# Start-up of the cross-attention loop reordered: first context chunk staged partly in the accumulator, first score unit split in two, head preparation interleaved with it

A Trainium2 kernel in raw Bass, reviewed for correctness before it was run.

## The reference

~~~python
import numpy as np
import jax
import jax.numpy as jnp
def _softmax(x, axis=-1):
    return jax.nn.softmax(x, axis=axis)
def _gelu(x):
    return jax.nn.gelu(x, approximate=True)
def _silu(x):
    return jax.nn.silu(x)
def _sigmoid(x):
    return jax.nn.sigmoid(x)
def _layernorm(x, axis=-1, eps=1e-05):
    m = jnp.mean(x, axis=axis, keepdims=True)
    v = jnp.var(x, axis=axis, keepdims=True)
    return (x - m) / jnp.sqrt(v + eps)
def _scatter_add(tgt, idx, src, axis=0):
    return tgt.at[idx].add(src)
def _segment_sum(src, seg, n):
    return jax.ops.segment_sum(src, seg, n)
kernel_name = 'mk_perceiver_d1_seqx_r4_b6d09a'
def setup_inputs(seed: int=0):
    np.random.seed(seed)
    _w = jnp.asarray
    def _rec_inputs():
        import jax
        import jax.numpy as jnp
        _rk = jax.random.key(seed)
        x = -0.0003929 + 0.9999 * jax.random.normal(jax.random.fold_in(_rk, 1), (1, 128, 512), jnp.float32)
        _lenS = 128 - jax.random.randint(jax.random.fold_in(_rk, 7), (1,), 0, max(1, 128 // 4) + 1, jnp.int32)
        _lenS2 = 12544 - jax.random.randint(jax.random.fold_in(_rk, 8), (1,), 0, max(1, 12544 // 4) + 1, jnp.int32)
        _ctx_2048P = jax.random.normal(jax.random.fold_in(_rk, 11), (1, 16, 512), jnp.float32)
        _ctx_2048c = jax.random.dirichlet(jax.random.fold_in(_rk, 511), 0.3 * jnp.ones((16,), jnp.float32), (1, 12544))
        _ctx_2048t = jnp.einsum('bsk,bkd->bsd', _ctx_2048c, _ctx_2048P)
        _ctx_2048t = _ctx_2048t * jax.lax.rsqrt(jnp.mean(jnp.square(_ctx_2048t)) + 1e-12) * 0.953939
        ctx_2048 = 2.81802e-05 + 1.00001 * (_ctx_2048t + 0.3 * jax.random.normal(jax.random.fold_in(_rk, 611), (1, 12544, 512), jnp.float32))
        return (x, ctx_2048)
    x, ctx_2048 = _rec_inputs()
    def _L0_xattn_setup():
        import jax, jax.numpy as jnp
        import numpy as np
        B, S, D = (8, 256, 512)
        H, HD = (16, 128)
        key = jax.random.key(seed)
        ks = jax.random.split(key, 6)
        fan_in = 1.0 / np.sqrt(D)
        return {'inputs_q': jax.random.normal(ks[0], (B, S, D), jnp.float32), 'inputs_kv': jax.random.normal(ks[1], (B, S, D), jnp.float32), 'Wq': jax.random.normal(ks[2], (D, H * HD), jnp.float32) * fan_in, 'Wk': jax.random.normal(ks[3], (D, H * HD), jnp.float32) * fan_in, 'Wv': jax.random.normal(ks[4], (D, H * HD), jnp.float32) * fan_in, 'Wo': jax.random.normal(ks[5], (H * HD, D), jnp.float32) * (1.0 / np.sqrt(H * HD))}
    _L0_xattn_all = _L0_xattn_setup()
    _L0_xattn_in = {k: v for k, v in _L0_xattn_all.items() if k in ('Wq', 'Wk', 'Wv', 'Wo')}
    del _L0_xattn_all
    def _L0_attn_setup():
        import jax, jax.numpy as jnp
        import numpy as np
        EPS = 1e-05
        CHUNK = 128
        def lightning_attn(q, k, v, ld, chunk=CHUNK):
            b, n, h, d = q.shape
            nc = n // chunk
            idx = jnp.arange(chunk)
            diff = idx[:, None] - idx[None, :]
            mask = diff >= 0
            D = jnp.exp(ld[:, None, None] * jnp.where(mask, diff, 0)) * mask
            q_decay = jnp.exp(ld[None, :] * (idx + 1)[:, None])
            k_decay = jnp.exp(ld[None, :] * (chunk - 1 - idx)[:, None])
            chunk_decay = jnp.exp(ld * chunk)
            qc = jnp.moveaxis(q.reshape(b, nc, chunk, h, d), 1, 0)
            kc = jnp.moveaxis(k.reshape(b, nc, chunk, h, d), 1, 0)
            vc = jnp.moveaxis(v.reshape(b, nc, chunk, h, d), 1, 0)
            def step(S, inp):
                qb, kb, vb = inp
                scores = jnp.einsum('bchd,bshd->bhcs', qb, kb) * D[None]
                o_intra = jnp.einsum('bhcs,bshd->bchd', scores, vb)
                o_inter = jnp.einsum('bchd,bhde->bche', qb, S) * q_decay[None, :, :, None]
                S_new = chunk_decay[None, :, None, None] * S + jnp.einsum('bshd,bshe->bhde', kb * k_decay[None, :, :, None], vb)
                return (S_new, o_intra + o_inter)
            S0 = jnp.zeros((b, h, d, d), dtype=q.dtype)
            S_final, oc = jax.lax.scan(step, S0, (qc, kc, vc))
            out = jnp.moveaxis(oc, 0, 1).reshape(b, n, h, d)
            return (out, S_final)
        def group_rmsnorm_fused_gate(o, gate, w, num_heads):
            b, n, d = o.shape
            hd = d // num_heads
            o = o * jax.nn.sigmoid(gate)
            og = o.reshape(b, n, num_heads, hd)
            og = og * jax.lax.rsqrt(jnp.mean(og * og, axis=-1, keepdims=True) + EPS)
            return og.reshape(b, n, d) * w
        key = jax.random.key(seed)
        ks = jax.random.split(key, 10)
        B, N, D, H = (2, 1024, 512, 16)
        HD = D // H
        s = 1.0 / np.sqrt(D)
        x = jax.random.normal(ks[0], (B, N, D), dtype=jnp.float32)
        log_decay = -jax.random.uniform(ks[1], (H,), dtype=jnp.float32, minval=0.01, maxval=1.0)
        Wq = jax.random.normal(ks[2], (D, D), dtype=jnp.float32) * s
        Wk = jax.random.normal(ks[3], (D, D), dtype=jnp.float32) * s
        Wv = jax.random.normal(ks[4], (D, D), dtype=jnp.float32) * s
        Wo = jax.random.normal(ks[5], (D, D), dtype=jnp.float32) * s
        Wg1 = jax.random.normal(ks[6], (D, HD), dtype=jnp.float32) * s
        Wg2 = jax.random.normal(ks[7], (HD, D), dtype=jnp.float32) / np.sqrt(HD)
        norm_w = jnp.ones((D,), dtype=jnp.float32)
        return {'x': x, 'log_decay': log_decay, 'Wq': Wq, 'Wk': Wk, 'Wv': Wv, 'Wo': Wo, 'Wg1': Wg1, 'Wg2': Wg2, 'norm_w': norm_w}
    _L0_attn_all = _L0_attn_setup()
    _L0_attn_in = {k: v for k, v in _L0_attn_all.items() if k in ('log_decay', 'Wq', 'Wk', 'Wv', 'Wo', 'Wg1', 'Wg2', 'norm_w')}
    del _L0_attn_all
    def _L0_ffn_setup():
        import jax, jax.numpy as jnp
        import numpy as np
        EPS = 1e-05
        def rms_norm(x):
            return x * jax.lax.rsqrt(jnp.mean(x * x, axis=-1, keepdims=True) + EPS)
        def act_quant(x):
            scale = 127.0 / jnp.clip(jnp.max(jnp.abs(x), axis=-1, keepdims=True), 1e-05)
            q = jnp.clip(jnp.round(x * scale), -128.0, 127.0) / scale
            return x + jax.lax.stop_gradient(q - x)
        def weight_quant(w):
            scale = 1.0 / jnp.clip(jnp.mean(jnp.abs(w)), 1e-05)
            q = jnp.clip(jnp.round(w * scale), -1.0, 1.0) / scale
            return w + jax.lax.stop_gradient(q - w)
        def bitlinear158(x, w, b):
            xq = act_quant(rms_norm(x))
            wq = weight_quant(w)
            return jnp.einsum('bsd,od->bso', xq, wq) + b
        def layer_norm(x, g, b):
            mu = jnp.mean(x, axis=-1, keepdims=True)
            var = jnp.mean((x - mu) ** 2, axis=-1, keepdims=True)
            return (x - mu) * jax.lax.rsqrt(var + EPS) * g + b
        key = jax.random.key(seed)
        ks = jax.random.split(key, 3)
        d, inner = (512, 2048)
        x = jax.random.normal(ks[0], (4, 512, d), dtype=jnp.float32)
        w1 = jax.random.normal(ks[1], (inner, d), dtype=jnp.float32) * 0.02
        b1 = jnp.zeros((inner,), jnp.float32)
        ln_g = jnp.ones((inner,), jnp.float32)
        ln_b = jnp.zeros((inner,), jnp.float32)
        w2 = jax.random.normal(ks[2], (d, inner), dtype=jnp.float32) * 0.02
        b2 = jnp.zeros((d,), jnp.float32)
        return {'x': x, 'w1': w1, 'b1': b1, 'ln_g': ln_g, 'ln_b': ln_b, 'w2': w2, 'b2': b2}
    _L0_ffn_all = _L0_ffn_setup()
    _L0_ffn_in = {k: v for k, v in _L0_ffn_all.items() if k in ('w1', 'b1', 'ln_g', 'ln_b', 'w2', 'b2')}
    del _L0_ffn_all
    return {'x': x, 'ctx_2048': ctx_2048, 'L0_xattn_Wq': _L0_xattn_in['Wq'], 'L0_xattn_Wk': _L0_xattn_in['Wk'], 'L0_xattn_Wv': _L0_xattn_in['Wv'], 'L0_xattn_Wo': _L0_xattn_in['Wo'], 'L0_attn_log_decay': _L0_attn_in['log_decay'], 'L0_attn_Wq': _L0_attn_in['Wq'], 'L0_attn_Wk': _L0_attn_in['Wk'], 'L0_attn_Wv': _L0_attn_in['Wv'], 'L0_attn_Wo': _L0_attn_in['Wo'], 'L0_attn_Wg1': _L0_attn_in['Wg1'], 'L0_attn_Wg2': _L0_attn_in['Wg2'], 'L0_attn_norm_w': _L0_attn_in['norm_w'], 'L0_ffn_w1': _L0_ffn_in['w1'], 'L0_ffn_b1': _L0_ffn_in['b1'], 'L0_ffn_ln_g': _L0_ffn_in['ln_g'], 'L0_ffn_ln_b': _L0_ffn_in['ln_b'], 'L0_ffn_w2': _L0_ffn_in['w2'], 'L0_ffn_b2': _L0_ffn_in['b2']}
def reference(x, ctx_2048, L0_xattn_Wq, L0_xattn_Wk, L0_xattn_Wv, L0_xattn_Wo, L0_attn_log_decay, L0_attn_Wq, L0_attn_Wk, L0_attn_Wv, L0_attn_Wo, L0_attn_Wg1, L0_attn_Wg2, L0_attn_norm_w, L0_ffn_w1, L0_ffn_b1, L0_ffn_ln_g, L0_ffn_ln_b, L0_ffn_w2, L0_ffn_b2):
    import jax
    import jax.numpy as jnp
    def _L0_xattn_ref(inputs_q, inputs_kv, Wq, Wk, Wv, Wo):
        import jax, jax.numpy as jnp
        import numpy as np
        B, S, D = (8, 256, 512)
        H, HD = (16, 128)
        b, sq, _ = inputs_q.shape
        skv = inputs_kv.shape[1]
        q = (inputs_q @ Wq).reshape(b, sq, H, HD) * (1.0 / np.sqrt(HD))
        k = (inputs_kv @ Wk).reshape(b, skv, H, HD)
        v = (inputs_kv @ Wv).reshape(b, skv, H, HD)
        scores = jnp.einsum('bqhd,bkhd->bhqk', q, k)
        attn = jax.nn.softmax(scores, axis=-1)
        ctx = jnp.einsum('bhqk,bkhd->bqhd', attn, v).reshape(b, sq, H * HD)
        return ctx @ Wo
    def _L0_attn_ref(x, log_decay, Wq, Wk, Wv, Wo, Wg1, Wg2, norm_w):
        import jax, jax.numpy as jnp
        import numpy as np
        EPS = 1e-05
        CHUNK = 128
        def lightning_attn(q, k, v, ld, chunk=CHUNK):
            b, n, h, d = q.shape
            nc = n // chunk
            idx = jnp.arange(chunk)
            diff = idx[:, None] - idx[None, :]
            mask = diff >= 0
            D = jnp.exp(ld[:, None, None] * jnp.where(mask, diff, 0)) * mask
            q_decay = jnp.exp(ld[None, :] * (idx + 1)[:, None])
            k_decay = jnp.exp(ld[None, :] * (chunk - 1 - idx)[:, None])
            chunk_decay = jnp.exp(ld * chunk)
            qc = jnp.moveaxis(q.reshape(b, nc, chunk, h, d), 1, 0)
            kc = jnp.moveaxis(k.reshape(b, nc, chunk, h, d), 1, 0)
            vc = jnp.moveaxis(v.reshape(b, nc, chunk, h, d), 1, 0)
            def step(S, inp):
                qb, kb, vb = inp
                scores = jnp.einsum('bchd,bshd->bhcs', qb, kb) * D[None]
                o_intra = jnp.einsum('bhcs,bshd->bchd', scores, vb)
                o_inter = jnp.einsum('bchd,bhde->bche', qb, S) * q_decay[None, :, :, None]
                S_new = chunk_decay[None, :, None, None] * S + jnp.einsum('bshd,bshe->bhde', kb * k_decay[None, :, :, None], vb)
                return (S_new, o_intra + o_inter)
            S0 = jnp.zeros((b, h, d, d), dtype=q.dtype)
            S_final, oc = jax.lax.scan(step, S0, (qc, kc, vc))
            out = jnp.moveaxis(oc, 0, 1).reshape(b, n, h, d)
            return (out, S_final)
        def group_rmsnorm_fused_gate(o, gate, w, num_heads):
            b, n, d = o.shape
            hd = d // num_heads
            o = o * jax.nn.sigmoid(gate)
            og = o.reshape(b, n, num_heads, hd)
            og = og * jax.lax.rsqrt(jnp.mean(og * og, axis=-1, keepdims=True) + EPS)
            return og.reshape(b, n, d) * w
        b, n, d = x.shape
        H = log_decay.shape[0]
        hd = d // H
        q = jax.nn.silu(jnp.einsum('bnd,de->bne', x, Wq).reshape(b, n, H, hd))
        k = jax.nn.silu(jnp.einsum('bnd,de->bne', x, Wk).reshape(b, n, H, hd))
        v = jax.nn.silu(jnp.einsum('bnd,de->bne', x, Wv).reshape(b, n, H, hd))
        o, _ = lightning_attn(q, k, v, log_decay)
        o = o.reshape(b, n, d)
        gate = jnp.einsum('bnk,kd->bnd', jnp.einsum('bnd,dk->bnk', x, Wg1), Wg2)
        o = group_rmsnorm_fused_gate(o, gate, norm_w, H)
        return jnp.einsum('bnd,de->bne', o, Wo)
    def _L0_ffn_ref(x, w1, b1, ln_g, ln_b, w2, b2):
        import jax, jax.numpy as jnp
        import numpy as np
        EPS = 1e-05
        def rms_norm(x):
            return x * jax.lax.rsqrt(jnp.mean(x * x, axis=-1, keepdims=True) + EPS)
        def act_quant(x):
            scale = 127.0 / jnp.clip(jnp.max(jnp.abs(x), axis=-1, keepdims=True), 1e-05)
            q = jnp.clip(jnp.round(x * scale), -128.0, 127.0) / scale
            return x + jax.lax.stop_gradient(q - x)
        def weight_quant(w):
            scale = 1.0 / jnp.clip(jnp.mean(jnp.abs(w)), 1e-05)
            q = jnp.clip(jnp.round(w * scale), -1.0, 1.0) / scale
            return w + jax.lax.stop_gradient(q - w)
        def bitlinear158(x, w, b):
            xq = act_quant(rms_norm(x))
            wq = weight_quant(w)
            return jnp.einsum('bsd,od->bso', xq, wq) + b
        def layer_norm(x, g, b):
            mu = jnp.mean(x, axis=-1, keepdims=True)
            var = jnp.mean((x - mu) ** 2, axis=-1, keepdims=True)
            return (x - mu) * jax.lax.rsqrt(var + EPS) * g + b
        h = jax.nn.silu(bitlinear158(x, w1, b1))
        h = jax.nn.gelu(h, approximate=False)
        h = layer_norm(h, ln_g, ln_b)
        return bitlinear158(h, w2, b2)
    x = x + _L0_xattn_ref(_layernorm(x, axis=-1), ctx_2048, L0_xattn_Wq, L0_xattn_Wk, L0_xattn_Wv, L0_xattn_Wo)
    x = x + _L0_attn_ref(_layernorm(x, axis=-1), L0_attn_log_decay, L0_attn_Wq, L0_attn_Wk, L0_attn_Wv, L0_attn_Wo, L0_attn_Wg1, L0_attn_Wg2, L0_attn_norm_w)
    x = x + _L0_ffn_ref(_layernorm(x, axis=-1), L0_ffn_w1, L0_ffn_b1, L0_ffn_ln_g, L0_ffn_ln_b, L0_ffn_w2, L0_ffn_b2)
    return x
_drawn_inputs = setup_inputs
def setup_inputs(seed=0):
    import zlib
    import numpy as np
    out = dict(_drawn_inputs(seed))
    spreads = {'L0_attn_norm_w': (1.0, 0.2),
     'L0_ffn_b1': (0.0, 0.1),
     'L0_ffn_ln_g': (1.0, 0.2),
     'L0_ffn_ln_b': (0.0, 0.1),
     'L0_ffn_b2': (0.0, 0.1)}
    factors = {}
    for name, (base, spread) in spreads.items():
        noise = np.random.default_rng([zlib.crc32(name.encode()), seed]).standard_normal(out[name].shape)
        drawn = base * np.exp(spread * noise) if base else spread * noise
        out[name] = jnp.asarray(drawn.astype(out[name].dtype))
    for name, factor in factors.items():
        out[name] = (out[name] * factor).astype(out[name].dtype)
    return out
~~~

## The kernel before

This version passed the check below.

Parts that the change does not touch are left out, as marked.

~~~python
from contextlib import ExitStack
import concourse.bass as bass
from concourse import mybir
P = 128
D = 512
KC = D // P
H = 16
HD = 128
SKV = 12544
CT = 7
CW = CT * P
NCH = SKV // CW
NU = NCH * H
PIECES = H
CHW = KC * CW + CT * D
PW = CHW // PIECES
QW = 4 * PW
F = 2048
AH = 16
AHD = D // AH
WP = 16
LAG = 2
PREP = 12
ABS0 = PREP
W0 = ABS0 + 2 * WP + 13
FIN = NU - H
EPS = 1e-5
CTX_SCALE = 4.0
Q_SCALE = 16.0
P_SCALE = 2.0 ** 15
EXP_SCALE = float(HD) ** -0.5 / (CTX_SCALE * Q_SCALE)
BIG = 1e30
MAGIC = 1.5 * 2.0 ** 23
ALU = mybir.AluOpType
ACT = mybir.ActivationFunctionType
# ... lines 36 to 38 left out
AX = mybir.AxisListType
ds = bass.ds
def perceiver_layer(nc, x_d, ctx_d, qk_d, vo_d, aw_d, wg1_d, wg2_d, w12_d, ld_d, normw_d, b1_d,
                    lng_d, lnb_d, b2_d, ident_d, diff_d, mask_d, out_d):
    es = ExitStack()
    with es:
        def sb(name, cols, dt=F32):
            return es.enter_context(nc.sbuf_tensor(name, [P, cols], dt))
        def pb(name, cols):
            return es.enter_context(nc.psum_tensor(name, [P, cols], F32))
        def sem(name):
            return es.enter_context(nc.semaphore(name))
        acc = sb("acc", H * D)
        qbuf = sb("qbuf", H * D)
        ctxbuf = sb("ctxbuf", 2 * CHW)
        raw = sb("raw", 2 * QW)
        prob = sb("prob", CW)
        pp = sb("pp", 2 * CW, F16)
# ... lines 57 to 73 left out
        alpha = sb("alpha", NU)
        mx = sb("mx", 4)
        rl = sb("rl", 1)
        wabs = sb("wabs", 2 * WP)
# ... lines 78 to 80 left out
        q16 = qbuf[:, :].bitcast(F16)
        c16 = ctxbuf[:, :].bitcast(F16)
        QLO = H * D
        CPAR = 2 * CHW
        CLO = CHW
        NAT = KC * CW
        ring_qk = tern[:, :].bitcast(F32)
        SL = 2 * D
        ring_vo = ctxbuf
        aw_q = ctxbuf[:, 4 * SL:4 * SL + KC * D]
        aw_k, aw_v, aw_o = (ctxbuf[:, CHW + n * KC * D:CHW + (n + 1) * KC * D] for n in range(3))
        decay = raw[:, 0:AH * P]
        b1b = qbuf[:, 0:F]
        lngb = qbuf[:, F:2 * F]
        lnbb = qbuf[:, 2 * F:3 * F]
        b2b = qbuf[:, 3 * F:3 * F + D]
        nwb = qbuf[:, 3 * F + D:3 * F + 2 * D]
        xt = x2
        un = sb("un", D)
        ut = sb("ut", D)
        ot = sb("ot", P)
        qt = sb("qt", HD)
        mhalf = sb("mhalf", AH)
        def slot(k, n=1):
            return acc[:, k * D:(k + n) * D]
        def h_rows_t(n):
            return prob[:, n * D // 2:(n + 1) * D // 2].bitcast(BF16) if n < 3 else raw[:, 0:D // 2].bitcast(BF16)
        ps_s = pb("ps_s", 1024)
        ps_t = pb("ps_t", 1024)
        ps_u = pb("ps_u", 512)
        ps_a = pb("ps_a", 512)
        ps_b = pb("ps_b", 512)
        ps_c = pb("ps_c", 512)
        def h_turned(n):
            return (ps_t, ps_s)[n // 2][:, (n % 2) * D:(n % 2) * D + D // 2].bitcast(BF16)
        in_x = sem("in_x")
        in_const = sem("in_const")
        in_qk = [sem(f"in_qk{k}") for k in range(4)]
        in_vo = [sem(f"in_vo{k}") for k in range(4)]
        in_ctx0 = [sem(f"in_ctx0{k}") for k in range(4)]
        in_ctx = sem("in_ctx")
        sp_step = sem("sp_step")
        in_pt = sem("in_pt")
        in_w = [sem(f"in_w{k}") for k in range(2)]
        in_wq = [sem(f"in_wq{k}") for k in range(2)]
        in_aw = sem("in_aw")
        in_aw2 = [sem(f"in_aw2{n}") for n in range(3)]
        in_bc = sem("in_bc")
        zeroed = sem("zeroed")
        dve = sem("dve")
        lnx = sem("lnx")
# ... lines 132 to 134 left out
        ytc = sem("ytc")
        q_mm = sem("q_mm")
        q_cp = sem("q_cp")
        qk_mm = sem("qk_mm")
        q_hi = sem("q_hi")
        q_lo = sem("q_lo")
        dec_p = sem("dec_p")
        dec_e = sem("dec_e")
        dec_m = sem("dec_m")
        ctx_hi = sem("ctx_hi")
        ctx_lo = sem("ctx_lo")
        s_done = sem("s_done")
        mx_done = sem("mx_done")
        nm_done = sem("nm_done")
# ... lines 149 to 153 left out
        l_done = sem("l_done")
        acc_done = sem("acc_done")
        w_abs = sem("w_abs")
        w_sum = sem("w_sum")
# ... lines 158 to 181 left out
        ap_mm = sem("ap_mm")
        f_sq = sem("f_sq")
        f_q = sem("f_q")
        f_tp = sem("f_tp")
        f_tc = sem("f_tc")
        h_mm = sem("h_mm")
        h_done = sem("h_done")
        h_exp = sem("h_exp")
        h_silu = sem("h_silu")
        h_gelu = sem("h_gelu")
        h_norm = sem("h_norm")
        h_sq = sem("h_sq")
        f2_q = sem("f2_q")
        f2_tp = sem("f2_tp")
        f2_tc = sem("f2_tc")
        f2_mm = sem("f2_mm")
        res = sem("res")
        stored = sem("stored")
        block = es.enter_context(nc.Block())
        @block.sync
        def _(sp):
            sp.dma_start(xin[:, :], x_d).then_inc(in_x, 16)
            sp.dma_start(ident[:, :], ident_d).then_inc(in_x, 16)
            for k in range(2):
                sp.dma_start(ring_qk[:, k * SL:(k + 1) * SL], qk_d[k]).then_inc(in_qk[k], 16)
            for k in range(2):
                sp.dma_start(raw[:, k * QW:(k + 1) * QW], ctx_d[k]).then_inc(in_ctx0[k], 16)
            for k in range(2, 4):
                sp.dma_start(ring_qk[:, k * SL:(k + 1) * SL], qk_d[k]).then_inc(in_qk[k], 16)
            for n in range(2, 4):
                sp.wait_ge(ctx_lo, 4 * (n - 1))
                sp.dma_start(raw[:, (n % 2) * QW:(n % 2 + 1) * QW], ctx_d[n]).then_inc(in_ctx0[n], 16)
            sp.dma_start(diff[:, :], diff_d).then_inc(in_const, 16)
            sp.dma_start(mask[:, :], mask_d).then_inc(in_const, 16)
            sp.dma_start(ld[:, :], ld_d.rearrange("(o n) -> o n", o=1).to_broadcast([P, AH])).then_inc(in_const, 16)
            sp.dma_start(wg1[:, :], wg1_d).then_inc(in_const, 16)
            sp.dma_start(wg2[0:AHD, :], wg2_d).then_inc(in_const, 16)
            for n in range(4, 6):
                sp.wait_ge(ctx_lo, 4 * (n - 1))
                if n > 4:
                    sp.wait_ge(in_ctx, 16)
                sp.dma_start(raw[:, (n % 2) * QW:(n % 2 + 1) * QW], ctx_d[n]).then_inc(in_ctx, 16)
            def prob_t(j, free=True):
                sp.wait_ge(lo_done, j + 1)
                sp.sem_inc(sp_step, 1)
                if free:
                    sp.wait_ge(u_done, j - 1)
                    sp.sem_inc(sp_step, 1)
                at = (j % 2) * 2 * CW
                sp.dma_start_transpose(pt[:, ds(at, 2 * CW)].rearrange("p (t q) -> p t q", q=P),
                                       pp[:, :]).then_inc(in_pt, 16)
            def load_ctx(i, k):
                sp.wait_ge(ctx_lo, i + PIECES + 1)
                sp.wait_ge(in_ctx, 4 * (i - 3) + 32)
                sp.dma_start(raw[:, k * QW:(k + 1) * QW], ctx_d[(i + 21) // 4]).then_inc(in_ctx, 16)
            prob_t(0, False)
            prob_t(1, False)
            for lo, hi in ((0, 7), (7, 11), (11, 25)):
                with sp.Fori(lo, hi) as g:
                    for k in range(8):
                        i = 8 * g + k
                        prob_t(i + LAG)
                        if k % 4 == 3:
                            load_ctx(i, k // 4)
                        if lo == 7:
                            n = i - (W0 - 1)
                            for q in range(2):
                                sp.wait_ge(in_w[q], 16 * (WP + 1))
                            sp.wait_ge(w_quant, n + (1 if k == 0 else 0))
                            sp.dma_start(wst[:, (k % 2) * D:(k % 2 + 1) * D], w12_d[n]).then_inc(in_wq[k % 2], 16)
            with sp.Fori(NU - 24, FIN) as i:
                prob_t(i + LAG)
            sp.wait_ge(u_done, FIN)
            for k in range(4):
                sp.dma_start(ring_vo[:, k * SL:(k + 1) * SL], vo_d[k]).then_inc(in_vo[k], 16)
            sp.dma_start(aw_q, aw_d[0]).then_inc(in_aw, 16)
            for i in range(FIN, FIN + LAG):
                prob_t(i + LAG)
            with sp.Fori(0, 3) as g:
                for k in range(4):
                    prob_t(4 * g + (FIN + 2 * LAG + k))
                    sp.wait_ge(out_mm, 4 * g + (k + 1))
                    sp.dma_start(ring_vo[:, k * SL:(k + 1) * SL], vo_d[4 * g + (k + 4)]).then_inc(in_vo[k], 16)
            sp.wait_ge(u_done, NU)
            for n, w in enumerate((aw_k, aw_v, aw_o)):
                sp.dma_start(w, aw_d[n + 1]).then_inc(in_aw2[n], 16)
            for dst, src, n in ((nwb, normw_d, D), (b1b, b1_d, F), (lngb, lng_d, F), (lnbb, lnb_d, F), (b2b, b2_d, D)):
                sp.dma_start(dst, src.rearrange("(o n) -> o n", o=1).to_broadcast([P, n])).then_inc(in_bc, 16)
            sp.wait_ge(res, 1)
            sp.dma_start(out_d, slot(15)).then_inc(stored, 16)
            sp.wait_ge(stored, 16)
        @block.gpsimd
        def _(pool):
            nc.gpsimd.memset(acc[:, :], 0.0).then_inc(acc_done, 1)
            nc.gpsimd.memset(nmax[:, 0:H], BIG).then_inc(zeroed, 1)
            nc.gpsimd.memset(mx[:, 1:2], 0.0).then_inc(q_lo, 1)
            nc.gpsimd.memset(lsum[:, 0:H], 0.0).then_inc(zeroed, 1)
            nc.gpsimd.memset(mhalf[:, :], -0.5).then_inc(zeroed, 1)
            pool.wait_ge(zeroed, 3)
            def rsqrt_guess(n, out, var, w):
                pool.wait_ge(lnx, n)
                nc.gpsimd.tensor_tensor(out, var, mhalf[:, 0:w], ALU.pow).then_inc(lna, 1)
            rsqrt_guess(1, st[:, 9:10], st[:, 8:9], 1)
            pool.wait_ge(w_sum, 1)
            nc.gpsimd.partition_all_reduce(wsc[:, 2:4], wsc[:, 0:2], P, bass.bass_isa.ReduceOp.add).then_inc(w_all, 1)
            rsqrt_guess(2, st[:, 9:10], st[:, 8:9], 1)
            rsqrt_guess(3, ms[:, 2 * AH:3 * AH], ms[:, AH:2 * AH], AH)
            for n in range(4, 8):
                k = 9 if n % 2 == 0 else 13
                rsqrt_guess(n, st[:, k:k + 1], st[:, k - 1:k], 1)
        @block.scalar
        def _(act):
            for k in range(2):
                act.dma_start(wst[:, k * D:(k + 1) * D], w12_d[k]).then_inc(in_w[k], 16)
            act.wait_ge(ytp, 1)
            nc.scalar.activation(xt[:, :], ps_t[:, 0:D], ACT.Copy).then_inc(ytc, 1)
            def q_copy(h):
                act.wait_ge(q_mm, h + 1)
                nc.scalar.activation(qt[:, :], ps_a[:, 0:HD], ACT.Copy).then_inc(q_cp, 1)
            def q_hi_part(h, k, load):
                act.wait_ge(qk_mm, h + 1)
                nc.scalar.activation(q16[:, ds(h * D, D)], ps_b[:, :], ACT.Copy, scale=Q_SCALE).then_inc(q_hi, 1)
                if load:
                    act.dma_start(ring_qk[:, k * SL:(k + 1) * SL], qk_d[h + 4]).then_inc(in_qk[k], 16)
            def exp_unit(u, first=False):
                act.wait_ge(nm_done, u + 1)
                if not first:
                    act.wait_ge(lo_done, u)
                nc.scalar.activation(prob[:, :], ps_s[:, 0:CW], ACT.Exp, bias=nmax[:, ds(u + H, 1)], scale=EXP_SCALE,
                                     accum_out=rsum[:, ds(u, 1)]).then_inc(exp_done, 1)
                nc.scalar.activation(alpha[:, ds(u, 1)], nmax[:, ds(u, 1)], ACT.Exp, bias=nmax[:, ds(u + H, 1)],
                                     scale=-1.0).then_inc(al_done, 1)
                act.wait_ge(exp_done, u + 1)
                if not first:
                    act.wait_ge(in_pt, 16 * u)
                nc.scalar.activation(pp[:, 0:CW], prob[:, :], ACT.Copy, scale=P_SCALE).then_inc(hi_done, 1)
            def split_hi(i):
                h = i % H
                act.wait_ge(in_ctx, 16 * (i // 4) + 16)
                nc.scalar.activation(c16[:, ds(((i // H + 1) % 2) * CPAR + h * PW, PW)],
                                     raw[:, ds((h % 8) * PW, PW)], ACT.Copy, scale=CTX_SCALE).then_inc(ctx_hi, 1)
            def main_unit(i):
                act.wait_ge(u_done, i)
                split_hi(i)
                exp_unit(i + LAG)
            for h in range(2):
                q_copy(h)
                q_hi_part(h, h, True)
            for n in range(4):
                act.wait_ge(in_ctx0[n], 16)
                nc.scalar.activation(c16[:, n * QW:(n + 1) * QW], raw[:, (n % 2) * QW:(n % 2 + 1) * QW], ACT.Copy,
                                     scale=CTX_SCALE).then_inc(ctx_hi, 4)
                if n == 1:
                    for h in range(2, 4):
                        q_copy(h)
                        q_hi_part(h, h, True)
            act.wait_ge(zeroed, 3)
            exp_unit(0, True)
            exp_unit(1)
            def prep_group(g, load):
                for k in range(4):
                    i = 4 * g + k
                    q_copy(i + 4)
                    exp_unit(i + LAG)
                    q_hi_part(i + 4, k, load)
                    split_hi(i)
            with act.Fori(0, 2) as g:
                prep_group(g, True)
            prep_group(2, False)
            with act.Fori(0, WP) as g:
                for k in range(2):
                    n = 2 * g + k
                    main_unit(n + ABS0)
                    act.wait_ge(in_w[k], 16 * g + 16)
                    nc.scalar.activation(un[:, :], wst[:, k * D:(k + 1) * D], ACT.Abs,
                                         accum_out=wabs[:, ds(n, 1)]).then_inc(w_abs, 1)
                    act.wait_ge(w_abs, n + 1)
                    act.dma_start(wst[:, k * D:(k + 1) * D], w12_d[(n + 2) % (2 * WP)]).then_inc(in_w[k], 16)
            with act.Fori(ABS0 + 2 * WP, FIN) as i:
                main_unit(i)
            for i in range(FIN, FIN + LAG):
                exp_unit(i + LAG)
            act.wait_ge(dec_p, 1)
            nc.scalar.activation(decay, decay, ACT.Exp).then_inc(dec_e, 1)
            def u_copy(h):
                act.wait_ge(ut_mm, h + 1)
                nc.scalar.activation(ut[:, :], ps_a[:, :], ACT.Copy).then_inc(ut_cp, 1)
            with act.Fori(0, H - 2 * LAG) as f:
                u_copy(f)
# ... lines 371 to 373 left out
            act.wait_ge(out_mm, H)
            nc.scalar.activation(x1[:, :], ps_c[:, :], ACT.Copy).then_inc(x1_done, 1)
            act.wait_ge(ytp, 2)
            nc.scalar.activation(slot(1), ps_t[:, 0:D], ACT.Copy).then_inc(ytc, 1)
            act.wait_ge(p_mm, 1)
            nc.scalar.activation(g1t[0:AHD, :], ps_a[0:AHD, 0:P], ACT.Copy).then_inc(g1_cp, 1)
            for n, src in enumerate((ps_s[:, 0:D], ps_s[:, D:2 * D])):
                act.wait_ge(p_mm, n + 2)
# ... lines 382 to 384 left out
            act.wait_ge(p_mm, 5)
            nc.scalar.activation(slot(7), ps_a[:, :], ACT.Silu).then_inc(a_silu, 1)
            nc.scalar.activation(rl[0:1, :], mhalf[0:1, 0:1], ACT.Gelu)
            act.wait_ge(at_mm, 1)
            nc.scalar.activation(slot(1), ps_t[:, 0:D], ACT.Copy).then_inc(at_cp, 1)
            act.wait_ge(ap_mm, 1)
            nc.scalar.activation(x2[:, :], ps_c[:, :], ACT.Copy).then_inc(x2_done, 1)
            act.wait_ge(f_tp, 1)
            nc.scalar.activation(prob[:, :].bitcast(BF16)[:, 0:D], ps_a[:, 0:D // 2].bitcast(BF16), ACT.Copy).then_inc(f_tc, 1)
            def h_tanh(n):
                act.wait_ge(h_done, n + 1)
# ... lines 396 to 406 left out
            for n in range(4):
                act.wait_ge(f2_tp, n + 1)
                nc.scalar.activation(h_rows_t(n), h_turned(n),
                                     ACT.Copy).then_inc(f2_tc, 1)
        @block.vector
        def _(v):
# ... lines 413 to 418 left out
            def refine(r, var, tmp):
                guesses[0] += 1
                v.wait_ge(lna, guesses[0])
                if var.shape[1] == 1:
                    link(nc.vector.scalar_tensor_tensor(tmp, r, var, r, ALU.mult, ALU.mult))
                else:
                    link(nc.vector.tensor_tensor(tmp, r, r, ALU.mult))
                    link(nc.vector.tensor_tensor(tmp, tmp, var, ALU.mult))
# ... lines 427 to 436 left out
            layer_norm(xin[:, :], x1[:, :])
            def q_lo_part(h):
                v.wait_ge(q_hi, h + 1)
                nc.vector.scalar_tensor_tensor(q16[:, ds(h * D + QLO, D)], ps_b[:, :], Q_SCALE, q16[:, ds(h * D, D)],
                                               ALU.mult, ALU.subtract).then_inc(q_lo, 1)
            def max_unit(u):
                v.wait_ge(s_done, u + 1)
                nc.vector.reduce_max(mx[:, 0:1], ps_s[:, 0:CW], AX.X).then_inc(mx_done, 1)
                v.wait_ge(mx_done, u + 1)
                nc.vector.scalar_tensor_tensor(nmax[:, ds(u + H, 1)], mx[:, 0:1], -EXP_SCALE, nmax[:, ds(u, 1)],
                                               ALU.mult, ALU.min).then_inc(nm_done, 1)
            def lo_unit(u):
                v.wait_ge(hi_done, u + 1)
                nc.vector.scalar_tensor_tensor(pp[:, CW:2 * CW], prob[:, :], P_SCALE, pp[:, 0:CW], ALU.mult,
                                               ALU.subtract).then_inc(lo_done, 1)
            def split_lo(i):
                h = i % H
                par = ((i // H + 1) % 2) * CPAR
                v.wait_ge(ctx_hi, i + PIECES + 1)
                nc.vector.scalar_tensor_tensor(c16[:, ds(par + CLO + h * PW, PW)], raw[:, ds((h % 8) * PW, PW)],
                                               CTX_SCALE, c16[:, ds(par + h * PW, PW)], ALU.mult,
                                               ALU.subtract).then_inc(ctx_lo, 1)
            def acc_unit(i):
                h = i % H
                v.wait_ge(al_done, i + 1)
                nc.vector.scalar_tensor_tensor(lsum[:, ds(i + H, 1)], lsum[:, ds(i, 1)], alpha[:, ds(i, 1)],
                                               rsum[:, ds(i, 1)], ALU.mult, ALU.add).then_inc(l_done, 1)
                v.wait_ge(u_done, i + 1)
                nc.vector.scalar_tensor_tensor(acc[:, ds(h * D, D)], acc[:, ds(h * D, D)], alpha[:, ds(i, 1)],
                                               ps_u[:, :], ALU.mult, ALU.add).then_inc(acc_done, 1)
            def main_unit(i):
                split_lo(i)
                max_unit(i + LAG)
                lo_unit(i + LAG)
                acc_unit(i)
            for h in range(2):
                q_lo_part(h)
            for n in range(4):
                v.wait_ge(ctx_hi, 4 * (n + 1))
                nc.vector.scalar_tensor_tensor(c16[:, CLO + n * QW:CLO + (n + 1) * QW],
                                               raw[:, (n % 2) * QW:(n % 2 + 1) * QW], CTX_SCALE,
                                               c16[:, n * QW:(n + 1) * QW], ALU.mult, ALU.subtract).then_inc(ctx_lo, 4)
                if n == 1:
                    for h in range(2, 4):
                        q_lo_part(h)
            v.wait_ge(zeroed, 3)
            v.wait_ge(acc_done, 1)
            max_unit(0)
            lo_unit(0)
            max_unit(1)
            lo_unit(1)
            with v.Fori(0, PREP) as i:
                max_unit(i + LAG)
                lo_unit(i + LAG)
                q_lo_part(i + 4)
                split_lo(i)
                acc_unit(i)
            with v.Fori(PREP, W0 - 12) as i:
                main_unit(i)
            v.wait_ge(w_abs, 2 * WP)
            nc.vector.tensor_reduce(wsc[:, 0:2], wabs[:, :].rearrange("p (m n) -> p m n", m=2), AX.X,
                                    ALU.add).then_inc(w_sum, 1)
            nc.vector.memset(mx[:, 1:2], 0.0).then_inc(w_quant, 1)
            with v.Fori(W0 - 12, W0 - 8) as i:
                main_unit(i)
            v.wait_ge(w_all, 1)
            link(nc.vector.tensor_scalar(wsc[:, 6:8], wsc[:, 2:4], 1.0 / (F * D), 1e-5, ALU.mult, ALU.max))
            link(nc.vector.reciprocal(wsc[:, 4:6], wsc[:, 6:8]))
            with v.Fori(W0 - 8, W0) as i:
                main_unit(i)
            for m in range(2):
                with v.Fori(0, WP // 2) as g:
                    for k in range(2):
                        n = 2 * g + (m * WP + k)
                        main_unit(n + W0)
# ... lines 512 to 532 left out
            def norm_head(f):
                v.wait_ge(l_done, f + (FIN + 1))
                nc.vector.reciprocal(rl[:, :], lsum[:, ds(f + NU, 1)]).then_inc(rl_done, 1)
                v.wait_ge(rl_done, f + 1)
                v.wait_ge(acc_done, f + (FIN + 2))
                nc.vector.tensor_scalar(un[:, :], acc[:, ds(f * D, D)], rl[:, 0:1], 1.0 / (P_SCALE * CTX_SCALE), ALU.mult,
                                        ALU.mult).then_inc(un_done, 1)
            def o_copy(f):
# ... lines 541 to 579 left out
            def row_factors(w, both):
                refine(st[:, 13:14], st[:, 12:13], st[:, 10:11])
                if both:
                    link(nc.vector.tensor_tensor(st[:, 14:15], st[:, 9:10], st[:, 13:14], ALU.mult))
                f = st[:, 14:15] if both else st[:, 13:14]
                link(nc.vector.tensor_scalar(st[:, 17:18], st[:, 17:18], f, 1e-5, ALU.mult, ALU.max))
                link(nc.vector.reciprocal(st[:, 18:19], st[:, 17:18]))
# ... lines 587 to 601 left out
            nc.vector.tensor_scalar(st[:, 12:13], st[:, 12:13], EPS, None, ALU.add).then_inc(lnx, 1)
            link(nc.vector.tensor_reduce(st[:, 17:18], y, AX.X, ALU.max, apply_absolute_value=True))
            row_factors(0, True)
            to_8_bits(y, slot(2)[:, 0:D // 2].bitcast(BF16), f_q)
            back_factor(0)
# ... lines 607 to 640 left out
            v.wait_ge(h_norm, 2)
            nc.vector.tensor_reduce(st[:, 48:49], slot(0, 2), AX.X, ALU.max, apply_absolute_value=True)
            v.wait_ge(h_sq, 4)
            link(nc.vector.tensor_reduce(st[:, 16:17], st[:, 20:24], AX.X, ALU.add))
            nc.vector.tensor_scalar(st[:, 12:13], st[:, 16:17], 1.0 / F, EPS, ALU.mult, ALU.add).then_inc(lnx, 1)
            v.wait_ge(h_norm, 4)
            link(nc.vector.tensor_reduce(st[:, 49:50], slot(2, 2), AX.X, ALU.max, apply_absolute_value=True))
            link(nc.vector.tensor_tensor(st[:, 17:18], st[:, 48:49], st[:, 49:50], ALU.max))
            row_factors(1, False)
            for n in range(4):
                to_8_bits(slot(n), slot(12 + n // 2)[:, (n % 2) * D // 2:(n % 2 + 1) * D // 2].bitcast(BF16), f2_q)
# ... lines 652 to 657 left out
        def _(pe):
            mm = nc.tensor.matmul
            def transposes(dst, src, n, idn):
                for k in range(n):
                    last = nc.tensor.transpose(dst[:, k * P:(k + 1) * P], src[:, k * P:(k + 1) * P], idn[:, :])
                return last
            pe.wait_ge(ydone, 1)
            transposes(ps_t, x1, KC, ident).then_inc(ytp, 1)
            pe.wait_ge(ytc, 1)
            def q_head(h, k):
                w = ring_qk[:, k * SL:(k + 1) * SL]
                pe.wait_ge(in_qk[k], 4 * (h - k) + 16)
                for c in range(KC):
                    last = mm(ps_a[:, 0:HD], w[:, c * HD:(c + 1) * HD], xt[:, c * P:(c + 1) * P], start=(c == 0),
                              stop=(c == KC - 1))
                last.then_inc(q_mm, 1)
            def q_prime(h, k):
                w = ring_qk[:, k * SL:(k + 1) * SL]
                pe.wait_ge(q_cp, h + 1)
                pe.wait_ge(q_lo, h + 1)
                for c in range(KC):
                    last = mm(ps_b[:, c * P:(c + 1) * P], w[:, D + c * P:D + (c + 1) * P], qt[:, :], start=True,
                              stop=True)
                last.then_inc(qk_mm, 1)
            def scores(u, first=False):
                if not first:
                    pe.wait_ge(exp_done, u)
                q = (u % H) * D
                par = ((u // H) % 2) * CPAR
                for c in range(KC):
                    for part, parts in ((0, (0, CLO)), (QLO, (0,))):
                        for o in parts:
                            for a, n in ((0, 512), (512, CW - 512)):
                                last = mm(ps_s[:, a:a + n], q16[:, ds(q + (part + c * P), P)],
                                          c16[:, ds(par + (o + c * CW + a), n)],
                                          start=(c == 0 and part == 0 and o == 0), stop=(c == KC - 1 and part == QLO))
                last.then_inc(s_done, 1)
            def values(i, tiles=range(CT)):
                if 0 in tiles:
                    pe.wait_ge(in_pt, 16 * i + 16)
                    pe.wait_ge(acc_done, i + 1)
                par = ((i // H) % 2) * CPAR
                turned = (i % 2) * 2 * CW
                for t in tiles:
                    for p, o in ((0, 0), (0, CLO), (CW, 0)):
                        last = mm(ps_u[:, :], pt[:, ds(turned + (p + t * P), P)],
                                  c16[:, ds(par + (o + NAT + t * D), D)],
                                  start=(t == 0 and p == 0 and o == 0), stop=(t == CT - 1 and p == CW),
                                  skip_group_check=True)
                if CT - 1 in tiles:
                    last.then_inc(u_done, 1)
            for h in range(2):
                q_head(h, h)
                q_prime(h, h)
            pe.wait_ge(ctx_lo, 8)
            pe.wait_ge(q_lo, 2 + 1)
            for h in range(2, 4):
                q_head(h, h)
                q_prime(h, h)
            scores(0, True)
            pe.wait_ge(q_lo, 4 + 1)
            scores(1)
            pe.wait_ge(ctx_lo, PIECES)
            with pe.Fori(0, PREP // 4) as g:
                for k in range(4):
                    i = 4 * g + k
                    q_head(i + 4, k)
                    scores(i + LAG)
                    q_prime(i + 4, k)
                    values(i)
            pe.wait_ge(q_lo, H + 1)
            with pe.Fori(PREP, FIN) as i:
                pe.wait_ge(ctx_lo, i + PIECES)
                scores(i + LAG)
                values(i)
            pe.wait_ge(ctx_lo, NCH * PIECES)
            for i in range(FIN, FIN + LAG):
                scores(i + LAG)
                values(i)
            mm(ps_c[:, :], ident[:, :], xin[:, :], start=True, stop=False, skip_group_check=True)
            def finish(f, k, unit=None, last_scores=None):
                w = ring_vo[:, k * SL:(k + 1) * SL]
                pe.wait_ge(un_done, f + 1)
                transposes(ps_a, un, KC, ident).then_inc(ut_mm, 1)
                if unit is not None:
                    values(unit, range(4))
                pe.wait_ge(in_vo[k], 4 * (f - k) + 16)
                pe.wait_ge(ut_cp, f + 1)
                for c in range(KC):
                    last = mm(ps_b[:, 0:HD], w[:, c * HD:(c + 1) * HD], ut[:, c * P:(c + 1) * P], start=(c == 0),
                              stop=(c == KC - 1))
                last.then_inc(o_mm, 1)
                if unit is not None:
                    values(unit, range(4, CT))
                pe.wait_ge(o_cp, f + 1)
                mm(ps_c[:, :], ot[:, :], w[:, D:2 * D], start=False, stop=False, skip_group_check=True).then_inc(out_mm, 1)
            with pe.Fori(0, 3) as g:
                for k in range(4):
                    f = 4 * g + k
                    scores(f + (FIN + 2 * LAG))
                    finish(f, k, f + (FIN + LAG))
            for k in range(4):
                f = H - 4 + k
                finish(f, k, f + FIN + LAG if f < H - LAG else None)
            def keep_warm(n):
                for _ in range(n):
                    mm(ps_s[:, 0:D], identb[:, :], tern[:, 0:D], start=True, stop=True)
            keep_warm(14)
            pe.wait_ge(ydone, 2)
            transposes(ps_t, acc, KC, ident).then_inc(ytp, 1)
            pe.wait_ge(ytc, 2)
            yt = slot(1)
            for c in range(KC):
                last = mm(ps_a[0:AHD, 0:P], wg1[:, c * AHD:(c + 1) * AHD], yt[:, c * P:(c + 1) * P], start=(c == 0),
                          stop=(c == KC - 1))
            last.then_inc(p_mm, 1)
# ... lines 774 to 780 left out
            pe.wait_ge(g1_cp, 1)
            mm(ps_b[:, :], g1t[0:AHD, :], wg2[0:AHD, :], start=True, stop=True).then_inc(p_mm, 1)
            pe.wait_ge(in_aw2[1], 16)
            for c in range(KC):
                last = mm(ps_a[:, :], yt[:, c * P:(c + 1) * P], aw_v[:, c * D:(c + 1) * D], start=(c == 0),
                          stop=(c == KC - 1))
            last.then_inc(p_mm, 1)
            pe.wait_ge(a_silu, 2)
            for j in range(4):
                dst = (ps_s, ps_s, ps_t, ps_t)[j]
                for e in range(4):
                    last = mm(dst[:, (j % 2) * D + e * P:(j % 2) * D + (e + 1) * P],
                              slot(5)[AHD * j:AHD * (j + 1), e * P:(e + 1) * P],
                              slot(3)[AHD * j:AHD * (j + 1), e * P:(e + 1) * P], start=True, stop=True)
                last.then_inc(sc_mm, 1)
            pe.wait_ge(a_silu, 3)
            for j in range(4):
                pe.wait_ge(sc_dec, j + 1)
                for e in range(4):
                    h = 4 * e + j
                    last = mm(ps_u[:, h * AHD:(h + 1) * AHD], slot(8 + j)[:, e * P:(e + 1) * P],
                              slot(7)[:, h * AHD:(h + 1) * AHD], start=True, stop=True)
            last.then_inc(ao_mm, 1)
            mm(ps_c[:, :], ident[:, :], x1[:, :], start=True, stop=False)
            keep_warm(16)
            pe.wait_ge(an_done, 1)
# ... lines 807 to 809 left out
            for c in range(KC):
                last = mm(ps_c[:, :], slot(1)[:, c * P:(c + 1) * P], aw_o[:, c * D:(c + 1) * D], start=False,
                          stop=(c == KC - 1))
            last.then_inc(ap_mm, 1)
            def second(n):
                pe.wait_ge(f2_tc, n + 1)
                for k in range(4):
                    c = 4 * n + k
                    last = mm(ps_c[:, :], h_rows_t(n)[:, k * P:(k + 1) * P], tern[:, WP * D + c * D:WP * D + (c + 1) * D],
                              start=(c == 0), stop=(c == WP - 1), skip_group_check=True)
                return last
            keep_warm(28)
            pe.wait_ge(f_q, 1)
            transposes(ps_a[:, 0:D // 2].bitcast(BF16), slot(2)[:, 0:D // 2].bitcast(BF16), KC, identb).then_inc(f_tp, 1)
            pe.wait_ge(f_tc, 1)
            pe.wait_ge(w_quant, 2 * WP + 1)
# ... lines 826 to 842 left out
def kernel(x, ctx_2048, L0_xattn_Wq, L0_xattn_Wk, L0_xattn_Wv, L0_xattn_Wo, L0_attn_log_decay, L0_attn_Wq,
# ... lines 844 to 848 left out
    def rows(w):
        n, m = w.shape[0] // P, w.shape[1]
        return w.reshape(n, P, m).transpose(1, 0, 2).reshape(P, n * m)
    ctx = np.asarray(ctx_2048).reshape(NCH, CT, P, D)
    ctx_t = ctx.reshape(NCH, CW, KC, P).transpose(0, 3, 2, 1).reshape(NCH, P, KC * CW)
    ctx_n = ctx.transpose(0, 2, 1, 3).reshape(NCH, P, CT * D)
    packed = np.concatenate([ctx_t, ctx_n], axis=2).reshape(NCH, P, 4, QW).transpose(0, 2, 1, 3)
    def heads(w):
        return np.asarray(w).reshape(KC, P, H, HD).transpose(2, 1, 0, 3).reshape(H, P, KC * HD)
    wk_t = np.asarray(L0_xattn_Wk).T.reshape(H, HD, D)
    wo = np.asarray(L0_xattn_Wo).reshape(H, HD, D)
    s, t = np.arange(P)[:, None], np.arange(P)[None, :]
    w1 = rows(np.asarray(L0_ffn_w1).T).reshape(P, WP, D).transpose(1, 0, 2)
    w2 = np.asarray(L0_ffn_w2).T.reshape(WP, P, D)
    arrays = {
        "x": np.asarray(x).reshape(P, D),
        "ctx": packed.reshape(NCH * 4, P, QW),
        "qk": np.concatenate([heads(L0_xattn_Wq), wk_t], axis=2),
        "vo": np.concatenate([heads(L0_xattn_Wv), wo], axis=2),
# ... lines 868 to 880 left out
    }
    nc = bacc.Bacc("TRN2", target_bir_lowering=False, num_devices=1)
    ins, args = {}, []
    for name, a in arrays.items():
        a = np.ascontiguousarray(a)
        ins[f"in_{name}"] = a
        args.append(nc.dram_tensor(f"in_{name}", a.shape, mybir.dt.from_np(a.dtype), kind="ExternalInput").ap())
    out = nc.dram_tensor("out", [P, D], F32, kind="ExternalOutput").ap()
    perceiver_layer(nc, *args, out)
    r = run_bass_kernel_spmd(nc, [ins], core_ids=[0])
    return r.results[0]["out"].reshape(1, P, D)
~~~

## The change

The change shortens the prologue before the steady attention loop. All four quarters of context chunk 0 are requested at once, with the last two landing in the upper half of `acc`, which is not needed yet and is zeroed afterwards. The first score unit starts as soon as the first quarter is split, and preparation of heads 1 to 3 is woven between the first units instead of running ahead of them. VectorE takes the first query copy so that ScalarE can begin splitting the context.

~~~diff
--- before.py
+++ after.py
@@ -102,8 +102,10 @@
         qt = sb("qt", HD)
         mhalf = sb("mhalf", AH)
         def slot(k, n=1):
             return acc[:, k * D:(k + n) * D]
+        def raw0(n):
+            return raw[:, n * QW:(n + 1) * QW] if n < 2 else acc[:, H // 2 * D + (n - 2) * QW:H // 2 * D + (n - 1) * QW]
         def h_rows_t(n):
             return prob[:, n * D // 2:(n + 1) * D // 2].bitcast(BF16) if n < 3 else raw[:, 0:D // 2].bitcast(BF16)
         ps_s = pb("ps_s", 1024)
         ps_t = pb("ps_t", 1024)
@@ -201,24 +203,23 @@
         @block.sync
         def _(sp):
             sp.dma_start(xin[:, :], x_d).then_inc(in_x, 16)
             sp.dma_start(ident[:, :], ident_d).then_inc(in_x, 16)
+            sp.dma_start(ring_qk[:, 0:SL], qk_d[0]).then_inc(in_qk[0], 16)
             for k in range(2):
-                sp.dma_start(ring_qk[:, k * SL:(k + 1) * SL], qk_d[k]).then_inc(in_qk[k], 16)
-            for k in range(2):
-                sp.dma_start(raw[:, k * QW:(k + 1) * QW], ctx_d[k]).then_inc(in_ctx0[k], 16)
+                sp.dma_start(raw0(k), ctx_d[k]).then_inc(in_ctx0[k], 16)
+            sp.dma_start(ring_qk[:, SL:2 * SL], qk_d[1]).then_inc(in_qk[1], 16)
+            for k in range(2, 4):
+                sp.dma_start(raw0(k), ctx_d[k]).then_inc(in_ctx0[k], 16)
             for k in range(2, 4):
                 sp.dma_start(ring_qk[:, k * SL:(k + 1) * SL], qk_d[k]).then_inc(in_qk[k], 16)
-            for n in range(2, 4):
-                sp.wait_ge(ctx_lo, 4 * (n - 1))
-                sp.dma_start(raw[:, (n % 2) * QW:(n % 2 + 1) * QW], ctx_d[n]).then_inc(in_ctx0[n], 16)
             sp.dma_start(diff[:, :], diff_d).then_inc(in_const, 16)
             sp.dma_start(mask[:, :], mask_d).then_inc(in_const, 16)
             sp.dma_start(ld[:, :], ld_d.rearrange("(o n) -> o n", o=1).to_broadcast([P, AH])).then_inc(in_const, 16)
             sp.dma_start(wg1[:, :], wg1_d).then_inc(in_const, 16)
             sp.dma_start(wg2[0:AHD, :], wg2_d).then_inc(in_const, 16)
             for n in range(4, 6):
-                sp.wait_ge(ctx_lo, 4 * (n - 1))
+                sp.wait_ge(ctx_lo, 4 * (n - 3))
                 if n > 4:
                     sp.wait_ge(in_ctx, 16)
                 sp.dma_start(raw[:, (n % 2) * QW:(n % 2 + 1) * QW], ctx_d[n]).then_inc(in_ctx, 16)
             def prob_t(j, free=True):
@@ -271,9 +272,8 @@
             sp.dma_start(out_d, slot(15)).then_inc(stored, 16)
             sp.wait_ge(stored, 16)
         @block.gpsimd
         def _(pool):
-            nc.gpsimd.memset(acc[:, :], 0.0).then_inc(acc_done, 1)
             nc.gpsimd.memset(nmax[:, 0:H], BIG).then_inc(zeroed, 1)
             nc.gpsimd.memset(mx[:, 1:2], 0.0).then_inc(q_lo, 1)
             nc.gpsimd.memset(lsum[:, 0:H], 0.0).then_inc(zeroed, 1)
             nc.gpsimd.memset(mhalf[:, :], -0.5).then_inc(zeroed, 1)
@@ -281,8 +281,13 @@
             def rsqrt_guess(n, out, var, w):
                 pool.wait_ge(lnx, n)
                 nc.gpsimd.tensor_tensor(out, var, mhalf[:, 0:w], ALU.pow).then_inc(lna, 1)
             rsqrt_guess(1, st[:, 9:10], st[:, 8:9], 1)
+            nc.gpsimd.memset(acc[:, 0:H // 2 * D], 0.0).then_inc(zeroed, 1)
+            pool.wait_ge(ctx_lo, PIECES)
+            nc.gpsimd.memset(acc[:, H // 2 * D:H * D], 0.0).then_inc(zeroed, 1)
+            pool.wait_ge(zeroed, 5)
+            nc.gpsimd.memset(mx[:, 2:3], 0.0).then_inc(acc_done, 1)
             pool.wait_ge(w_sum, 1)
             nc.gpsimd.partition_all_reduce(wsc[:, 2:4], wsc[:, 0:2], P, bass.bass_isa.ReduceOp.add).then_inc(w_all, 1)
             rsqrt_guess(2, st[:, 9:10], st[:, 8:9], 1)
             rsqrt_guess(3, ms[:, 2 * AH:3 * AH], ms[:, AH:2 * AH], AH)
@@ -323,22 +328,26 @@
             def main_unit(i):
                 act.wait_ge(u_done, i)
                 split_hi(i)
                 exp_unit(i + LAG)
-            for h in range(2):
-                q_copy(h)
-                q_hi_part(h, h, True)
-            for n in range(4):
+            def ctx0_hi(n):
                 act.wait_ge(in_ctx0[n], 16)
-                nc.scalar.activation(c16[:, n * QW:(n + 1) * QW], raw[:, (n % 2) * QW:(n % 2 + 1) * QW], ACT.Copy,
+                nc.scalar.activation(c16[:, n * QW:(n + 1) * QW], raw0(n), ACT.Copy,
                                      scale=CTX_SCALE).then_inc(ctx_hi, 4)
-                if n == 1:
-                    for h in range(2, 4):
-                        q_copy(h)
-                        q_hi_part(h, h, True)
+            ctx0_hi(0)
+            q_hi_part(0, 0, True)
+            ctx0_hi(1)
+            ctx0_hi(2)
+            q_copy(1)
+            ctx0_hi(3)
+            q_hi_part(1, 1, True)
+            q_copy(2)
             act.wait_ge(zeroed, 3)
             exp_unit(0, True)
+            q_hi_part(2, 2, True)
+            q_copy(3)
             exp_unit(1)
+            q_hi_part(3, 3, True)
             def prep_group(g, load):
                 for k in range(4):
                     i = 4 * g + k
                     q_copy(i + 4)
@@ -468,24 +477,28 @@
                 split_lo(i)
                 max_unit(i + LAG)
                 lo_unit(i + LAG)
                 acc_unit(i)
-            for h in range(2):
-                q_lo_part(h)
-            for n in range(4):
+            def ctx0_lo(n):
                 v.wait_ge(ctx_hi, 4 * (n + 1))
-                nc.vector.scalar_tensor_tensor(c16[:, CLO + n * QW:CLO + (n + 1) * QW],
-                                               raw[:, (n % 2) * QW:(n % 2 + 1) * QW], CTX_SCALE,
+                nc.vector.scalar_tensor_tensor(c16[:, CLO + n * QW:CLO + (n + 1) * QW], raw0(n), CTX_SCALE,
                                                c16[:, n * QW:(n + 1) * QW], ALU.mult, ALU.subtract).then_inc(ctx_lo, 4)
-                if n == 1:
-                    for h in range(2, 4):
-                        q_lo_part(h)
+            v.wait_ge(q_mm, 1)
+            nc.vector.tensor_copy(qt[:, :], ps_a[:, 0:HD]).then_inc(q_cp, 1)
+            ctx0_lo(0)
+            q_lo_part(0)
+            ctx0_lo(1)
+            ctx0_lo(2)
             v.wait_ge(zeroed, 3)
-            v.wait_ge(acc_done, 1)
             max_unit(0)
+            q_lo_part(1)
+            ctx0_lo(3)
             lo_unit(0)
+            q_lo_part(2)
             max_unit(1)
             lo_unit(1)
+            q_lo_part(3)
+            v.wait_ge(acc_done, 1)
             with v.Fori(0, PREP) as i:
                 max_unit(i + LAG)
                 lo_unit(i + LAG)
                 q_lo_part(i + 4)
@@ -678,21 +691,22 @@
                 for c in range(KC):
                     last = mm(ps_b[:, c * P:(c + 1) * P], w[:, D + c * P:D + (c + 1) * P], qt[:, :], start=True,
                               stop=True)
                 last.then_inc(qk_mm, 1)
-            def scores(u, first=False):
+            def scores(u, first=False, blocks=range(KC)):
                 if not first:
                     pe.wait_ge(exp_done, u)
                 q = (u % H) * D
                 par = ((u // H) % 2) * CPAR
-                for c in range(KC):
+                for c in blocks:
                     for part, parts in ((0, (0, CLO)), (QLO, (0,))):
                         for o in parts:
                             for a, n in ((0, 512), (512, CW - 512)):
                                 last = mm(ps_s[:, a:a + n], q16[:, ds(q + (part + c * P), P)],
                                           c16[:, ds(par + (o + c * CW + a), n)],
                                           start=(c == 0 and part == 0 and o == 0), stop=(c == KC - 1 and part == QLO))
-                last.then_inc(s_done, 1)
+                if KC - 1 in blocks:
+                    last.then_inc(s_done, 1)
             def values(i, tiles=range(CT)):
                 if 0 in tiles:
                     pe.wait_ge(in_pt, 16 * i + 16)
                     pe.wait_ge(acc_done, i + 1)
@@ -705,19 +719,22 @@
                                   start=(t == 0 and p == 0 and o == 0), stop=(t == CT - 1 and p == CW),
                                   skip_group_check=True)
                 if CT - 1 in tiles:
                     last.then_inc(u_done, 1)
-            for h in range(2):
-                q_head(h, h)
-                q_prime(h, h)
+            q_head(0, 0)
+            q_prime(0, 0)
+            pe.wait_ge(q_lo, 1 + 1)
+            pe.wait_ge(ctx_lo, 4)
+            scores(0, True, range(0, 2))
+            q_head(1, 1)
             pe.wait_ge(ctx_lo, 8)
-            pe.wait_ge(q_lo, 2 + 1)
-            for h in range(2, 4):
-                q_head(h, h)
-                q_prime(h, h)
-            scores(0, True)
-            pe.wait_ge(q_lo, 4 + 1)
+            scores(0, True, range(2, 4))
+            q_prime(1, 1)
+            q_head(2, 2)
+            q_prime(2, 2)
             scores(1)
+            q_head(3, 3)
+            q_prime(3, 3)
             pe.wait_ge(ctx_lo, PIECES)
             with pe.Fori(0, PREP // 4) as g:
                 for k in range(4):
                     i = 4 * g + k
~~~

## The check

The check is the build for the chip, then a run in the instruction-level simulator with its race detector on. The run must end, and the outputs must be finite and agree with the reference within bounds. The ways it can end:

A. it passes
B. a data race: two accesses to the same memory (SBUF, PSUM or DRAM) that nothing orders, a PSUM bank conflict among them
C. a semaphore race: a wait that different increments can meet, or an increment or clear that is not ordered with a wait and can change what the wait sees
D. deadlock or hang: instructions wait on each other for ever, whether the build finds the cycle, the simulator stops, or the run times out
E. NaN or inf turns up in an output or on the way
F. wrong values: finite, but they differ from the reference by more than the check allows
G. a read of memory that was never written or still holds another tile's data, or an access out of bounds
H. the build refuses the kernel: no space, an operand or instruction that the hardware rules do not allow, or a check of the builder such as low-precision accumulation
I. the chip stops the program with an error

## The review, before the run

**Staging in `acc` (least trusted place).** `raw0(2)` is `acc[:, 4096:5888]` and `raw0(3)` is `acc[:, 5888:7680]`, inside 8192 columns. The writers are two SP DMAs and the readers are `ctx0_hi` and `ctx0_lo`. The upper memset follows `pool.wait_ge(ctx_lo, PIECES)`. `ctx_lo` goes 4, 8, 12, 16 on VectorE alone, and each `ctx0_lo(n)` waits `ctx_hi >= 4*(n+1)`. So 16 implies that every read by both engines is complete.

The lower memset covers 0:4096, which nothing else uses yet. Together the two memsets cover the whole buffer.

**`acc_done` and `zeroed`.** The single initial `acc_done` increment now comes from `memset(mx[:, 2:3])`, after `pool.wait_ge(zeroed, 5)`. VectorE waits `acc_done >= 1` before the loop's first `acc_unit`, and `values(i)` keeps its counts. `zeroed` increments 4 and 5 follow the pool's own wait for 3, so the `>= 3` waits on ScalarE and VectorE still mean the first three memsets. Column 2 of `mx` is disjoint from column 0, which `reduce_max` writes.

**`raw` reuse.** SP reloads slot 0 at `ctx_lo >= 4` and slot 1 at `ctx_lo >= 8`. Those are the counts at which quarters 0 and 1 have been read by both engines.

**`q_cp`, `qt`, `ps_a`.** VectorE makes increment 1 and ScalarE makes 2 onward. ScalarE's `q_copy(1)` waits `q_mm >= 2`. PE reaches that only after `q_prime(0)`, which waited `q_cp >= 1`. This orders both the two writers of `qt` and the two sources of `q_cp`. Each later `q_head(h)` follows `q_prime(h-1)`, which waited for the previous copy, so `ps_a` is free.

**`ps_b`, `q_lo`.** The pool supplies 1 and the parts supply 2 to 5. `q_prime(h)` waits `h+1`, so both readers of the previous head are done. `scores(0)` has an explicit wait for 2. `scores(1)` needs 3, waited in `q_prime(2)`. `scores(2)` needs 4, waited in `q_prime(3)`. `scores(3)` needs 5, waited in `q_prime(4)` one trip earlier.

**Split score group.** Quarter 0 is 1792 columns, exactly blocks 0 and 1 of 896, and quarter 1 is blocks 2 and 3. The waits are `ctx_lo >= 4` and `>= 8`. `start` occurs only at `c == 0`, `stop` only at `c == 3`, and `s_done` rises once. `q_head(1)` in between writes `ps_a`, another bank, so the written-bits of `ps_s` survive. The existing kernel already leaves a `ps_c` group open across `keep_warm(16)` without `skip_group_check` and passed the check, so the check accepts this interleaving.

**`ps_s`.** `scores(1)` waits `exp_done >= 1`. That exponential waited `nm_done`, so the max has been read too.

**Deadlock walk.**
- PE finishes `scores(0)` needing only `ctx_lo` 8 and `q_lo` 2, both supplied before VectorE waits for `s_done`.
- ScalarE's `q_copy(1)`, `q_hi_part(1)` and `q_copy(2)` need PE steps that do not depend on `exp_done`.
- `q_prime(2)` needs `q_cp` 3 and `q_lo` 3. VectorE gives the latter right after `max_unit(0)`.
- `exp_unit(0)` precedes `q_hi_part(2)` and `q_copy(3)`. PE's `scores(1)`, which stands before `q_head(3)`, needs that exponential.
- `exp_unit(1)` needs `lo_done` 1, transpose 0 and `nm_done` 2. VectorE's `lo_unit(0)` and `q_lo_part(2)` come before `max_unit(1)`, with `q_hi` 3 already given.
- `q_prime(3)` gets `q_cp` 4 and `q_lo` 4, then `q_hi_part(3)` and `q_lo_part(3)` follow. No cycle found.
- SP's prologue waits for the first two quarters of chunk 1 need only `ctx_lo` 4 and 8 and its own first load.

**Other.** `mx` reuse between units 0 and 1 on VectorE stays ordered through `exp_done` and `s_done`. `qk` ring reloads still follow `qk_mm`. The constant loads now issue earlier, into buffers that must stay live until the later stage. Arithmetic and accumulation order are unchanged; the VectorE copy is fp32 like the one it replaces. The Trainium skill's page on PSUM says `first_mm` clears only its own bank in the written quadrants, which fits the split group.

Chances: A 92, B 3, C 1, D 1, E 0.5, F 1, G 0.5, H 1, I 0.

Forecast: A

## The result

The version passed the check.

## Which parts matter

Each of these was run through the same check:

- the change without its part at lines 205 to 220 (from `for k in range(2):`) of the kernel before: read memory that it had not written, or went out of bounds ("RuntimeError: Attempt to read data for sbuf tensor acc (id: 6) accessed memory that's uninitialized")
- the change without its part at lines 275 to 285 (from `nc.gpsimd.memset(acc[:, :], 0.0).then_inc(acc_done, 1)`) of the kernel before: failed with a data race ("RaceCondition: Single-core race (core 0) / WRITE(acc) without proper synchronization with prior op WRITE(acc) which is Pool instruction #5, but this WRITE is only synchronized with Pool instructions through #4. The current op is SDMA packets on HWDGE queue of SP (qSPDynamicHW) engines 0,1,2,3,4,5,6,7,8,9,10,11,12,13,14,15 (#6 on engine 0). / Prior Instruction I-598 :  PL Memset out=[dt.float32@acc_set:[[8192, 128], [1, 8192]]] mode=Const constant=0  update:S[acc_done]++1")
- the change without its part at lines 694 to 720 (from `last.then_inc(s_done, 1)`) of the kernel before: deadlocked ("DeadlockException: Deadlock detected! / simulate(): machine quiescent with 21 timeline(s) still parked — deadlock: /   core 0 I-1371: parked on SemWait { wait: SyncWait { sync_type: semaphore, id: 143, ant_name: Some("s_done"), wait_mode: sem_ge_imm, wait_value: Some(1), wait_reg: None }, receive_overhead_ns: 7 }")

## Why

**Staging in `acc`.** `raw0(2)` and `raw0(3)` are `acc` columns 4096:5888 and 5888:7680. Two SP DMAs write them, `ctx0_hi` and `ctx0_lo` read them, and GpSimd zeroes columns 4096:8192 afterwards. That memset stands behind `pool.wait_ge(ctx_lo, PIECES)`. VectorE is the only source of `ctx_lo` and adds 4 per quarter. Each `ctx0_lo(n)` first waits `ctx_hi` at 4*(n+1), so 16 means both engines have read all four quarters.

Two left-out runs decide here.
- With the old GpSimd part, the whole-buffer memset at the start has nothing that orders it against the staging DMAs, and the tool reports `WRITE(acc) without proper synchronization with prior op WRITE(acc)`.
- With the old SP part, quarters 2 and 3 go to `raw` while the splits read `acc`, and the tool reports the `acc` memory as uninitialized.

The load address and the zeroing therefore had to move together with the read address; no run tried the load order apart from the load address.

**Counts of `acc_done` and `zeroed`.** One `acc_done` increment, on `memset(mx[:, 2:3], 0.0)`, follows `pool.wait_ge(zeroed, 5)`, so it covers both halves. Put on both memsets instead, it would run one ahead of `pe.wait_ge(acc_done, i + 1)`, and `values` could overwrite `ps_u` before `acc_unit` read it (not run). Increments 4 and 5 of `zeroed` come after GpSimd's own wait for 3, so the waits for 3 elsewhere keep their meaning.

**Order of the prologue.** VectorE now runs `max_unit(0)` before `q_lo_part(1)`. That does not deadlock, because the new PE order reaches the end of `scores(0, ...)` on `q_lo` 2 and `ctx_lo` 8, both supplied before `max_unit(0)`.

The third left-out run restores the old PE prologue. There PE stands at `pe.wait_ge(q_lo, 2 + 1)`, which comes before `scores(0, True)`. VectorE stands in `max_unit(0)`, which comes before `q_lo_part(1)`. GpSimd and `q_lo_part(0)` give only 2, so PE waits for VectorE's next increment and VectorE waits for PE's `s_done`. The message names an instruction parked on `s_done` at value 1. The PE side of the cycle is read from the code.

**Shared `qt` and `ps_a`.** VectorE makes the first copy and ScalarE the rest. `q_copy(1)` needs `q_mm` 2, from `q_head(1)`, which PE runs after `q_prime(0)` waited `q_cp` 1. So the writers of `qt` and the two sources of `q_cp` are ordered. Had `q_head(1)` stood before `q_prime(0)`, `ps_a` could have been overwritten under the first copy (not run).

**The split score group.** Quarter 0 holds 1792 columns, which is blocks 0 and 1 of 896; quarter 1 holds blocks 2 and 3. The `ctx_lo` waits of 4 and 8 match. `start` is true only at `c == 0`, and `q_head(1)` in between writes `ps_a`, another bank. The Trainium skill's page on PSUM says a first matmul clears bits only in its own bank and the quadrants it writes, so the partial sum survives. `if KC - 1 in blocks:` keeps `s_done` at one increment per unit.

**Not settled.** No run removes one wait alone, such as the one on `ctx_lo` before the upper memset. The speed gain is not shown either.

## On a chip

Nothing shown ran on a chip, so the pass leaves real timing and any benefit of the new order open. The code orders the reused regions by semaphore waits, not by expected durations, and the Trainium skill's GPSIMD page says consecutive Pool instructions do not synchronise its cores; here `pool.wait_ge(zeroed, 5)` supplies that wait before `acc_done` rises.

## The review in hindsight

The forecast was right, and two steps decided it. The first took `ctx_lo` at 16 back through `ctx_hi`, which shows that both readers of the staged quarters have finished before the upper memset. The second was the deadlock walk, above all "PE finishes `scores(0)` needing only `ctx_lo` 8 and `q_lo` 2, both supplied before VectorE waits for `s_done`." The run with the old PE prologue fails on that dependency: there PE needs `q_lo` 3 first, and VectorE can supply it only after `max_unit(0)`.

The review also rightly named the staging in `acc` as the place of least trust; two of the three left-out runs fail there.

One item was left open. "The constant loads now issue earlier, into buffers that must stay live until the later stage" states a requirement and does not close it. The declarations of those buffers fall in lines left out, so the code shown could not settle it; the passing run found no fault there.

## What to carry to other kernels

When a buffer with a later purpose is borrowed as staging, move its initialisation behind the last staged read and check that load address, read address and zeroing all changed together; leaving one behind gave a race in one run and an uninitialised read in another. When the instruction order of one engine in a prologue changes, walk every engine's list again with semaphore values, because the new VectorE order deadlocked against the old PE order. When an accumulation group is split around other matmuls, check that `start` still comes only with the first matmul into each bank and `stop` only with the last, that the completion increment still occurs once, and that the matmuls in between use another bank or write other quadrants.
